# A change to a kernel

A Trainium2 kernel in raw Bass. Each change is traced through the code before it is run; then its result is given, and at the end why.

## The inputs

From the reference program:

~~~python
kernel_name = 'mk_recurrent_d2_jaxref_r8_7e1c09'
~~~

The reference program's inputs, by name, type and shape:

~~~text
L0_attn_x: float32 [8, 512, 128]
L0_attn_wq: float32 [128, 128]
L0_attn_wk: float32 [128, 128]
L0_attn_wv: float32 [128, 128]
L0_attn_wo: float32 [128, 128]
L0_ffn_positions: int32 [128]
L0_ffn_theta: float32 [32]
L0_ffn_gamma1: float32 [128]
L0_ffn_gamma2: float32 [128]
L0_ffn_q_w: float32 [128, 1024]
L0_ffn_q_b: float32 [1024]
L0_ffn_k_w: float32 [128, 1024]
L0_ffn_k_b: float32 [1024]
L0_ffn_v_w: float32 [128, 1024]
L0_ffn_v_b: float32 [1024]
L0_ffn_o_w: float32 [1024, 128]
L0_ffn_o_b: float32 [128]
L0_ffn_router_w: float32 [128, 31]
L0_ffn_router_b: float32 [31]
L0_ffn_sh_w1: float32 [128, 128]
L0_ffn_sh_b1: float32 [128]
L0_ffn_sh_w2: float32 [128, 128]
L0_ffn_sh_b2: float32 [128]
L0_ffn_re_w1: float32 [31, 128, 128]
L0_ffn_re_b1: float32 [31, 128]
L0_ffn_re_w2: float32 [31, 128, 128]
L0_ffn_re_b2: float32 [31, 128]
L1_attn_q_w: float32 [128, 128]
L1_attn_k_w: float32 [128, 128]
L1_attn_v_w: float32 [128, 128]
L1_attn_b_w: float32 [4, 128]
L1_attn_q_cw: float32 [128, 4]
L1_attn_k_cw: float32 [128, 4]
L1_attn_v_cw: float32 [128, 4]
L1_attn_fir_short_w: float32 [4, 32, 5]
L1_attn_fir_long_w: float32 [4, 32, 64]
L1_attn_mlp1_w: float32 [128, 144]
L1_attn_mlp1_b: float32 [128]
L1_attn_mlp2_w: float32 [4, 128]
L1_attn_mlp2_b: float32 [4]
L1_attn_logit_temp: float32 [1]
L1_attn_conv_res_logit: float32 [4]
L1_attn_norm_w: float32 [32]
L1_attn_o_w: float32 [128, 128]
L1_ffn_gate_W: float32 [8, 128]
L1_ffn_W_gate: float32 [8, 512, 128]
L1_ffn_W_up: float32 [8, 512, 128]
L1_ffn_W_down: float32 [8, 128, 512]
~~~

## The kernel

This version passes the check below. Parts that the changes do not touch are left out, as marked.

~~~python
from contextlib import ExitStack
import concourse.bass as bass
from concourse import mybir
import numpy as np
F32 = mybir.dt.float32
BF16 = mybir.dt.bfloat16
ALU = mybir.AluOpType
ACT = mybir.ActivationFunctionType
AX = mybir.AxisListType
P = 128
B, S = 8, 512
NB = S // P
NT = B * NB
NEG = -1.0e30
LN_EPS = 1e-5
H0, D0 = 16, 8
GROUPS_Q = (0, 0, 1, 1, 0, 2)
GROUPS_K = (0, 1, 0, 1, 2, 0)
R0 = len(GROUPS_Q) * D0
H1, D1 = 16, 64
NPAIR = H1 // 2
WCOLS = 2 * P + 4
# ... lines 23 to 28 stand in the diff
        self.eng, self.sem, self.n = eng, sem, 0
    def restart(self):
        self.eng.sem_clear(self.sem)
        self.n = 0
    def __call__(self, ins):
        self.n += 1
        ins.then_inc(self.sem, 1)
        self.eng.wait_ge(self.sem, self.n)
class Signals:
    def __init__(self, nc, ctx, prefix):
        self.nc, self.prefix, self.handles = nc, prefix, []
        ctx.callback(self.close)
    def __call__(self, name):
        self.handles.append(self.nc.alloc_semaphore(self.prefix + name))
# ... lines 43 to 46 left out
def after(eng, sem, count):
    if not isinstance(count, int) or count > 0:
        eng.wait_ge(sem, count)
def bc(ap, n, axis=1):
    u = ap.unsqueeze(axis)
    shape = list(u.shape)
    shape[axis] = n
    return u.to_broadcast(shape)
def prepare(nc, d, st):
    with ExitStack() as ctx:
        sb = lambda name, shape, dt=F32: ctx.enter_context(nc.sbuf_tensor("p_" + name, shape, dt))
        ps = [ctx.enter_context(nc.psum_tensor(f"prep_ps{i}", [P, 512], F32)) for i in range(7)]
        sem = Signals(nc, ctx, "p_")
# ... lines 60 to 83 left out
        parts = [sb(f"parts{i}", [P, 3, S], BF16) for i in range(2)]
        theta = sb("theta", [P, 1])
        sign = sb("sign", [P, 1])
        pos = sb("pos", [P, S])
        ang = sb("ang", [P, S])
# ... lines 89 to 94 stand in the diff
        ms_ready, rms_ready, xf_ready, acc_ready = sem("ms_ready"), sem("rms_ready"), sem("xf_ready"), sem("acc_ready")
        xnT_done, xfT_done, xnT_ready, xfT_ready = sem("xnT_done"), sem("xfT_done"), sem("xnT_ready"), sem("xfT_ready")
        qk_done, v_done, v_ready = sem("qk_done"), sem("v_done"), sem("v_ready")
        prod_ready, rot_ready, high_ready, rest_ready = sem("prod_ready"), sem("rot_ready"), sem("high_ready"), sem("rest_ready")
# ... lines 99 to 105 stand in the diff
                             (st["ident"][:, :], d["ident"]), (st["maskf"][:, 0, :], d["mask_q"]),
                             (st["maskf"][:, 1, :], d["mask_k"]), (theta[:, :], d["theta"]),
                             (sign[:, :], d["sign"]), (st["self"][:, :, :], d["sel"]),
                             (gamma[:, :], d["gamma1"].partition_broadcast(P)),
# ... lines 110 to 115 stand in the diff
                sp.wait_ge(xfT_ready, b + 1)
                sp.dma_start(d["xfT"][b, :, :], xfT[:, :]).then_inc(xfT_stored, 16)
                for i in range(2):
                    sp.wait_ge(low_ready, 2 * b + i + 1)
                    sp.dma_start(d["parts"][i, b, :, :, :].rearrange("t p s -> p t s"),
                                 parts[i][:, :, :]).then_inc(stores, 16)
            load(0, 0)
            load(1, 1)
            with sp.Fori(0, B // 2 - 1) as i:
                for s in range(2):
                    b = i * 2 + s
                    sp.wait_ge(xn_ready, b + 1)
                    load(b + 2, s)
                    store(b)
            store(B - 2)
            store(B - 1)
            sp.wait_ge(stores, 32 * B)
            sp.wait_ge(xfT_stored, 16 * B)
        @block.vector
        def _(v):
# ... lines 136 to 142 stand in the diff
            step(nc.vector.tensor_scalar(ang[:, :], pos[:, :], theta[:, 0:1], None, ALU.mult))
            step(nc.vector.tensor_scalar(turns[:, :], ang[:, :], float(1 / (2 * np.pi)), None, ALU.mult))
            step(nc.vector.tensor_scalar(turns[:, :], turns[:, :], 12582912.0, None, ALU.add))
            step(nc.vector.tensor_scalar(turns[:, :], turns[:, :], 12582912.0, None, ALU.subtract))
            c1 = 6.28125
# ... lines 148 to 158 left out
            step(nc.vector.tensor_tensor(red[:, :], red[:, :], over[:, :], ALU.subtract))
# ... lines 160 to 162 left out
            def norm(b, s):
# ... lines 164 to 173 left out
                step(nc.vector.reciprocal(rstd[:, :], sd[:, :]))
                v.wait_ge(xnT_done, b)
                v.wait_ge(ssq_ready, b)
                for t in range(NB):
                    last = nc.vector.tensor_scalar(xn[:, t, :], xs[s][:, t, :], mv[:, t, 0:1], rstd[:, t:t + 1],
                                                   ALU.subtract, ALU.mult)
# ... lines 180 to 183 left out
                step(nc.vector.reciprocal(rrms[:, :], rms[:, :]))
# ... lines 185 to 191 left out
                nc.vector.tensor_tensor(st["acc"][:, bass.ds(b * NB, NB), :], xf[:, :, :], bc(ob[:, :], NB), ALU.add)\
# ... lines 193 to 208 left out
        def _(g):
            with g.Fori(0, B) as b:
                for i in range(2):
                    g.wait_ge(prod_ready, 2 * b + i + 1)
                    nc.gpsimd.tensor_tensor(rot[i][:, :], t1[i][:, :], t2[i][:, :], ALU.add).then_inc(rot_ready, 1)
                    g.wait_ge(high_ready, 2 * b + i + 1)
                    nc.gpsimd.tensor_tensor(rest[i][:, :], rot[i][:, :], parts[i][:, 0, :], ALU.subtract)\
                        .then_inc(rest_ready, 1)
                    g.wait_ge(mid_ready, 2 * b + i + 1)
                    nc.gpsimd.tensor_tensor(parts[i][:, 2, :], rest[i][:, :], parts[i][:, 1, :], ALU.subtract)\
                        .then_inc(low_ready, 1)
        @block.scalar
        def _(a):
# ... lines 222 to 233 left out
            def copies(b):
                a.wait_ge(xnT_done, b + 1)
                a.wait_ge(v_done, b)
                nc.scalar.copy(xnT[:, :], ps[0][:, :]).then_inc(xnT_ready, 1)
                a.wait_ge(xfT_done, b + 1)
                a.wait_ge(xfT_stored, 16 * b)
                nc.scalar.copy(xfT[:, :], ps[1][:, :]).then_inc(xfT_ready, 1)
                a.wait_ge(v_done, b + 1)
                nc.scalar.copy(st["v0"][:, bass.ds(b * NB, NB), :, 0:D0],
                               ps[6][:, :].rearrange("p (t h e) -> p t h e", t=NB, h=H0)).then_inc(v_ready, 1)
            def split(b):
                a.wait_ge(stores, 32 * b)
                for i in range(2):
                    a.wait_ge(rot_ready, 2 * b + i + 1)
                    nc.scalar.copy(parts[i][:, 0, :], rot[i][:, :]).then_inc(high_ready, 1)
                    a.wait_ge(rest_ready, 2 * b + i + 1)
                    nc.scalar.copy(parts[i][:, 1, :], rest[i][:, :]).then_inc(mid_ready, 1)
            roots(0)
            copies(0)
            with a.Fori(1, B) as b:
                roots(b)
                split(b - 1)
                copies(b)
            split(B - 1)
        @block.tensor
        def _(pe):
            pe.wait_ge(consts_in, 16 * n_consts)
            with pe.Fori(0, B) as b:
                pe.wait_ge(xn_ready, b + 1)
                pe.wait_ge(xnT_ready, b)
                for t in range(NB):
                    last = nc.tensor.transpose(ps[0][:, t * P:(t + 1) * P], xn[:, t, :], st["ident"][:, :])
# ... lines 266 to 275 left out
                    last = nc.tensor.matmul(ps[6][:, t * P:(t + 1) * P], xnT[:, t * P:(t + 1) * P],
                                            w0[:, 4 * P:5 * P], start=True, stop=True)
                last.then_inc(v_done, 1)
                pe.wait_ge(xf_ready, b + 1)
                pe.wait_ge(xfT_ready, b)
# ... lines 281 to 497 stand in the diff
    n_pairs = NPAIR * B
    steps = 3 * n_pairs
    BLOCKS = (((3, 0),), ((2, 0), (0, 3 * P)), ((1, 0),))
    with ExitStack() as ctx:
        sb = lambda name, shape, dt=F32: ctx.enter_context(nc.sbuf_tensor("a1_" + name, shape, dt))
        ps = lambda name, shape: ctx.enter_context(nc.psum_tensor("a1_" + name, shape, F32))
        sem = Signals(nc, ctx, "a1_")
        two = lambda name, shape, dt=F32: [sb(f"{name}{i}", shape, dt) for i in range(2)]
        s_ps = [ps(f"s_ps{i}", [P, 2, 512]) for i in range(2)]
        pt_ps = ps("pt_ps", [P, 2, 512])
        X, Y = ps("x_ps", [P, 512]), ps("y_ps", [P, 512])
# ... lines 509 to 511 left out
        xT = two("xT", [P, S])
        tables = [[sb("cosq", [P, S]), sb("sinq", [P, S])], [st["cos1"], st["sin1"]]]
        qT, kT = two("qT", [P, S]), two("kT", [P, S])
        sw, t1, t2 = two("sw", [P, S]), two("t1", [P, S]), two("t2", [P, S])
        v_ = two("v", [P, NB, 4 * P])
        p = [sb(f"p{i}", [P, 2, 512]) for i in range(4)]
        nmax, den, rden = ([sb(f"{name}{i}", [P, 4]) for i in range(4)] for name in ("nmax", "den", "rden"))
        e = two("e", [P, 2, NB, S])
        cx = sb("cx", [P, NPAIR, S])
        oT = sb("oT", [P, S])
# ... lines 522 to 525 left out
        s_done, max_ready, exp_done, rden_ready = sem("s_done"), sem("max_ready"), sem("exp_done"), sem("rden_ready")
        p_ready, pT_done, e_ready = sem("p_ready"), sem("pT_done"), sem("e_ready")
        ctx_done, cx_ready, o_done, oT_ready = sem("ctx_done"), sem("cx_ready"), sem("o_done"), sem("oT_ready")
        y_done, acc_ready = sem("y_done"), sem("acc_ready")
        block = ctx.enter_context(nc.Block())
        halves = [slice(h * D1, (h + 1) * D1) for h in range(2)]
# ... lines 532 to 548 left out
        def _(pe):
            def project(n, c):
# ... lines 551 to 563 left out
                nc.tensor.matmul(X[:, :], w[:, k, c * P:(c + 1) * P], xT[b % 2][:, :], start=True, stop=True)\
                    .then_inc(qk_done, 1)
            def project_v(i):
# ... lines 567 to 576 left out
                nc.tensor.matmul(X[:, :], xT[b % 2][:, t * P:(t + 1) * P], wv[:, half * 512:(half + 1) * 512],
                                 start=True, stop=True).then_inc(vp_done, 1)
            def scores(g):
                n, out = g // 3, s_ps[g % 2]
                s = n % 2
                pe.wait_ge(rot_ready, 2 * n + 2)
                after(pe, exp_done, g - 1)
                for at, (i, c) in enumerate(BLOCKS[g % 3]):
                    for h, hh in enumerate(halves):
                        nc.tensor.matmul(out[:, h, c:c + width(i)], qT[s][hh, i * P:(i + 1) * P], kT[s][hh, 0:width(i)],
                                         start=(at == 0), stop=False, skip_group_check=True)
                for i, c in BLOCKS[g % 3]:
                    for h in range(2):
                        last = nc.tensor.matmul(out[:, h, c + i * P:c + width(i)], st["identb"][:, :], st["maskb"][:, 0, :],
                                                start=False, stop=True, skip_group_check=True)
                last.then_inc(s_done, 1)
            def transposes(g):
                pe.wait_ge(p_ready, g + 1)
                after(pe, e_ready, g)
                for i, c in BLOCKS[g % 3]:
                    for h in range(2):
                        for j in range(i + 1):
                            at = slice(c + j * P, c + (j + 1) * P)
                            last = nc.tensor.transpose(pt_ps[:, h, at], p[g % 4][:, h, at], st["ident"][:, :])
                last.then_inc(pT_done, 1)
            def values(n):
                k, s = n % NPAIR, (n // 4) % 2
                pe.wait_ge(e_ready, 3 * n + 3)
                pe.wait_ge(v_ready, NB * (n // 4) + NB)
                after(pe, cx_ready, n)
                if k == 0:
                    after(pe, acc_ready, n // NPAIR)
                for j in range(NB):
                    for h, hh in enumerate(halves):
                        at = (n % 4) * P + h * D1
                        last = nc.tensor.matmul(Y[hh, j * P:S], v_[s][:, j, at:at + D1], e[n % 2][:, h, j, j * P:S],
                                                start=(j == 0), stop=(j == NB - 1), skip_group_check=True)
                last.then_inc(ctx_done, 1)
# ... lines 615 to 620 left out
            def by_token(b):
                pe.wait_ge(oT_ready, b + 1)
                for t in range(NB):
                    last = nc.tensor.transpose(Y[:, t * P:(t + 1) * P], oT[:, t * P:(t + 1) * P], st["ident"][:, :])
                last.then_inc(y_done, 1)
# ... lines 626 to 655 left out
        def _(v):
# ... lines 657 to 660 left out
            def rotate(n, c):
# ... lines 662 to 664 left out
                nc.vector.stream_shuffle(sw[c][:, :], X[:, :], [i ^ 1 for i in range(32)]).then_inc(sw_ready, 1)
# ... lines 666 to 671 left out
            def maxima(g):
                v.wait_ge(s_done, g + 1)
                for at, (i, c) in enumerate(BLOCKS[g % 3]):
                    last = nc.vector.tensor_reduce(nmax[g % 4][:, 2 * at:2 * at + 2], s_ps[g % 2][:, :, c:c + width(i)],
                                                   AX.X, ALU.max, negate=True)
                last.then_inc(max_ready, 1)
            def reciprocals(g):
                v.wait_ge(exp_done, g + 1)
                cols = 2 * len(BLOCKS[g % 3])
                nc.vector.reciprocal(rden[g % 4][:, 0:cols], den[g % 4][:, 0:cols]).then_inc(rden_ready, 1)
            def biased(n):
# ... lines 683 to 686 left out
                nc.vector.tensor_scalar(cx[:, k, :], Y[:, :], wo[:, k, P:P + 1], None, ALU.add).then_inc(cx_ready, 1)
            def add(b):
                v.wait_ge(y_done, b + 1)
                at = st["acc"][:, b * NB:(b + 1) * NB, :]
                nc.vector.tensor_tensor(at, at, Y[:, :].rearrange("p (t d) -> p t d", d=P), ALU.add).then_inc(acc_ready, 1)
# ... lines 692 to 715 left out
        def _(gp):
            def rotated(n, c):
                gp.wait_ge(prod_ready, 2 * n + c + 1)
                after(gp, s_done, 3 * (n - 1))
                dst = (qT, kT)[c][n % 2]
                nc.gpsimd.tensor_tensor(dst[:, :], t1[c][:, :], t2[c][:, :], ALU.add).then_inc(rot_ready, 1)
            def scale(g):
                gp.wait_ge(rden_ready, g + 1)
                for at, (i, c) in enumerate(BLOCKS[g % 3]):
                    for h in range(2):
                        piece = p[g % 4][:, h, c:c + width(i)]
# ... lines 727 to 741 left out
        def _(a):
            def exps(g):
                a.wait_ge(max_ready, g + 1)
                after(a, pT_done, g - 3)
                after(a, rden_ready, g - 3)
                for at, (i, c) in enumerate(BLOCKS[g % 3]):
                    for h in range(2):
                        col = slice(2 * at + h, 2 * at + h + 1)
                        last = nc.scalar.activation(p[g % 4][:, h, c:c + width(i)], s_ps[g % 2][:, h, c:c + width(i)], ACT.Exp,
                                                    bias=nmax[g % 4][:, col], accum_out=den[g % 4][:, col])
                last.then_inc(exp_done, 1)
            def keep(g):
# ... lines 754 to 759 left out
                last.then_inc(e_ready, 1)
            def copy_v(i):
                group, t = i // NB, i % NB
                a.wait_ge(vp_done, i + 1)
                after(a, ctx_done, 4 * (group - 1))
                nc.scalar.copy(v_[group % 2][:, t, :], X[:, :]).then_inc(v_ready, 1)
            def copy_o(b):
                a.wait_ge(o_done, b + 1)
                after(a, y_done, b)
                nc.scalar.copy(oT[:, :], Y[:, :]).then_inc(oT_ready, 1)
# ... lines 770 to 782 left out
def route(nc, d, st):
    G = 2 * NB
    rounds = NT // G
    with ExitStack() as ctx:
        sb = lambda name, shape, dt=F32: ctx.enter_context(nc.sbuf_tensor("r_" + name, shape, dt))
        sem = Signals(nc, ctx, "r_")
        psb = lambda name: ctx.enter_context(nc.psum_tensor("r_" + name, [P, 512], F32))
# ... lines 790 to 800 left out
        top, den, rden, vmax, kmax = (sb(n, [P, G]) for n in ("top", "den", "rden", "vmax", "kmax"))
# ... lines 802 to 806 left out
        consts_in, stores, dve = sem("consts_in"), sem("stores"), sem("dve_steps")
# ... lines 808 to 812 left out
        def _(sp):
            for dst, src in ((gamma[:, :], d["gamma2"].partition_broadcast(P)), (wr[:, :], d["router_w"]),
                             (rb[:, :], d["router_b"].partition_broadcast(P)), (down[:, :], d["down"].partition_broadcast(P))):
                sp.dma_start(dst, src).then_inc(consts_in, 16)
# ... lines 817 to 823 left out
            sp.wait_ge(stores, 48 * rounds)
        @block.vector
        def _(v):
            step = Chain(v, dve)
            v.wait_ge(consts_in, 64)
            with v.Fori(0, rounds) as b:
                step.restart()
                at = st["acc"][:, bass.ds(b * G, G), :]
# ... lines 832 to 848 left out
                nc.vector.tensor_tensor(lg[:, :, :], lg[:, :, :], bc(top[:, :], NE, 2), ALU.subtract).then_inc(lg_ready, 1)
# ... lines 850 to 872 left out
                nc.vector.tensor_tensor(lo, rest[:, :, :], mid, ALU.subtract).then_inc(gates_ready, 1)
        @block.scalar
        def _(a):
            with a.Fori(0, rounds) as b:
# ... lines 877 to 889 left out
                nc.scalar.activation(ex[:, :, :], lg[:, :, :], ACT.Exp).then_inc(ex_ready, 1)
# ... lines 891 to 896 left out
        def _(pe):
            pe.wait_ge(consts_in, 64)
# ... lines 899 to 902 left out
                    last = nc.tensor.transpose(bank(anT_ps, t), an[:, t, :], st["ident"][:, :])
# ... lines 904 to 913 left out
                    nc.tensor.transpose(g3_ps[0:3 * NE, 64 * t:64 * t + 64].bitcast(BF16), g3[:, t, :], st["identb"][:, :])
                    last = nc.tensor.transpose(bank(gT_ps, t)[0:NE, :], gates[:, t, :], st["ident"][:, :])
                last.then_inc(gT_done, 1)
def experts(nc, d, st):
    n_exp = NE + 1
    per = 2 * n_exp
    SLOTS = 4
    with ExitStack() as ctx:
        sb = lambda name, shape, dt=F32: ctx.enter_context(nc.sbuf_tensor("x_" + name, shape, dt))
        sem = Signals(nc, ctx, "x_")
        psb = lambda name: ctx.enter_context(nc.psum_tensor("x_" + name, [P, 512], F32))
        two = lambda name, shape, dt=F32: [sb(f"{name}{i}", shape, dt) for i in range(2)]
        h_ps, g_ps, y_ps = ([psb(f"{n}{i}") for i in range(2)] for n in ("h_ps", "g_ps", "y_ps"))
        w = [sb(f"w{c}", [P, 2 * P + 1]) for c in range(SLOTS)]
        b2 = sb("b2", [NE, P])
# ... lines 929 to 938 left out
        consts_in, stores = sem("consts_in"), sem("stores")
# ... lines 940 to 942 left out
        used = [sem(f"used{c}") for c in range(SLOTS)]
# ... lines 944 to 949 left out
        def rounds(eng, unit, head=None, tail=None):
# ... lines 951 to 962 left out
        def wait_used_before(eng, r, i, c, q):
            if c:
                eng.wait_ge(used[c - 1], r * (2 * turns) + i * 2 + (q + 1))
            else:
                eng.wait_ge(used[SLOTS - 1], r * (2 * turns) + i * 2 + (q - 1))
        @block.sync
        def _(sp):
            for dst, src in ((b2[:, :], d["b2"]), (sh_b2[:, :], d["sh_b2"]),
                             (self_[:, :, :], d["sel_e"])):
                sp.dma_start(dst, src).then_inc(consts_in, 16)
            with sp.Fori(0, B // 2) as r:
                sp.wait_ge(y_ready, r * 2)
                for q in range(2):
                    for dst, name in ((anT, "anT"), (g3T, "g3T"), (gT, "gT")):
                        sp.dma_start(dst[q][:, :], d[name][r * 2 + q, :, :]).then_inc(seq_in[q], 16)
# ... lines 978 to 1051 left out
def join0(nc, d, st):
    with ExitStack() as ctx:
        sb = lambda name, shape, dt=F32: ctx.enter_context(nc.sbuf_tensor("j_" + name, shape, dt))
        sem = Signals(nc, ctx, "j_")
        psb = lambda name: ctx.enter_context(nc.psum_tensor("j_" + name, [P, 512], F32))
        y_ps, cT_ps, s_ps, hT_ps = psb("y_ps"), psb("cT_ps"), psb("s_ps"), psb("hT_ps")
# ... lines 1058 to 1065 left out
        y_done, cT_done, s_done, hT_done = sem("y_done"), sem("cT_done"), sem("s_done"), sem("hT_done")
# ... lines 1067 to 1082 left out
                nc.gpsimd.tensor_copy(cs[:, :, :], st["ctx0"][:, bass.ds(b * NB, NB), :]).then_inc(cs_ready, 1)
# ... lines 1084 to 1090 left out
                    last = nc.tensor.transpose(y_ps[:, k * P:(k + 1) * P], yT[:, k * P:(k + 1) * P], st["ident"][:, :])
# ... lines 1092 to 1095 left out
                    last = nc.tensor.transpose(cT_ps[:, k * P:(k + 1) * P], cs[:, k, :], st["ident"][:, :])
# ... lines 1097 to 1106 left out
                    last = nc.tensor.transpose(hT_ps[:, k * P:(k + 1) * P], hs[:, k, :], st["ident"][:, :])
                last.then_inc(hT_done, 1)
        @block.vector
        def _(v):
            step = Chain(v, dve)
            with v.Fori(0, B) as b:
                step.restart()
                at = st["acc"][:, bass.ds(b * NB, NB), :]
# ... lines 1115 to 1154 left out
def project1(nc, d, st):
    with ExitStack() as ctx:
        sb = lambda name, shape, dt=F32: ctx.enter_context(nc.sbuf_tensor("q_" + name, shape, dt))
        sem = Signals(nc, ctx, "q_")
        ps = [ctx.enter_context(nc.psum_tensor(f"q_ps{i}", [P, 512], F32)) for i in range(8)]
# ... lines 1160 to 1176 left out
        consts_in, stores, dve = sem("consts_in"), sem("stores"), sem("dve_steps")
# ... lines 1178 to 1184 left out
        sg_ready, zero = sem("sg_ready"), sem("zero")
# ... lines 1186 to 1217 left out
        def _(pe):
            pe.wait_ge(consts_in, 64)
            with pe.Fori(0, B) as b:
# ... lines 1221 to 1239 left out
                    last = nc.tensor.transpose(ps[7][:, t * P:(t + 1) * P], shT[:, t * P:(t + 1) * P], st["ident"][:, :])
# ... lines 1241 to 1245 left out
                        last = nc.tensor.transpose(ps[4 + i][:, t * P:(t + 1) * P], src[:, t, :], st["ident"][:, :])
# ... lines 1247 to 1249 left out
                for h in range(HL):
                    hh = slice(h * CH, (h + 1) * CH)
# ... lines 1252 to 1256 left out
        def _(v):
# ... lines 1258 to 1260 left out
            with v.Fori(0, B) as b:
# ... lines 1262 to 1295 left out
                heads = lambda ap: ap.rearrange("p (g e) -> p g e", e=CH)
# ... lines 1297 to 1339 left out
def filter_and_solve(nc, d, st):
    per = 8
    n = P // per
    with ExitStack() as ctx:
        sb = lambda name, shape, dt=F32: ctx.enter_context(nc.sbuf_tensor("l_" + name, shape, dt))
        sem = Signals(nc, ctx, "l_")
        ps = [ctx.enter_context(nc.psum_tensor(f"l_ps{i}", [P, 512], F32)) for i in range(2)]
# ... lines 1347 to 1349 left out
        piece = lambda ap, i: ap[:, i * 4:(i + 1) * 4, :].rearrange("p t c -> p (t c)")
# ... lines 1351 to 1372 left out
        def _(pe):
# ... lines 1374 to 1380 left out
            with pe.Fori(0, n // 2) as i:
                for s in range(2):
                    pe.wait_ge(band_in[s], i * 16 + 16)
                    pe.wait_ge(ready, i * 2)
                    for k in range(per):
                        c = i * (2 * per) + (s * per + k)
                        out = ps[s][:, k * NT:(k + 1) * NT]
                        nc.tensor.matmul(out, band[s][:, k, 0:P], tiles[:, :, 1:NB + 1, c], start=True, stop=False,
                                         skip_group_check=True)
# ... lines 1390 to 1416 left out
def scan(nc, d, st):
    with ExitStack() as ctx:
        sb = lambda name, shape, dt=F32: ctx.enter_context(nc.sbuf_tensor("c_" + name, shape, dt))
        sem = Signals(nc, ctx, "c_")
        ps = [ctx.enter_context(nc.psum_tensor(f"c_ps{i}", [P, 512], F32)) for i in range(8)]
# ... lines 1422 to 1426 left out
        at = sb("at", [P, HL, B, P])
# ... lines 1428 to 1431 left out
        consts_in, zero = sem("consts_in"), sem("zero")
# ... lines 1433 to 1462 left out
        def _(pe):
            pe.wait_ge(zero, 1)
            def clear(banks):
                for bank in banks:
                    nc.tensor.matmul(bank[:, :], zeros[0:1, 0:P], zeros[0:1, :], start=True, stop=False,
                                     skip_group_check=True)
# ... lines 1469 to 1568 left out
def gate1(nc, d, st):
    G = NB * HL
    with ExitStack() as ctx:
        sb = lambda name, shape, dt=F32: ctx.enter_context(nc.sbuf_tensor("g_" + name, shape, dt))
        sem = Signals(nc, ctx, "g_")
        ps = [ctx.enter_context(nc.psum_tensor(f"g_ps{i}", [P, 512], F32)) for i in range(8)]
# ... lines 1575 to 1577 left out
        b1 = sb("b1", [P, 1])
        b2 = sb("b2", [P, 4])
# ... lines 1580 to 1589 left out
        top, den, rden, rs = (sb(n, [P, G]) for n in ("top", "den", "rden", "rs"))
        mix, o, on, osq = (sb(n, [P, S]) for n in ("mix", "o", "on", "osq"))
        rt = sb("rt", [P, G])
        oT = sb("oT", [P, S])
        consts_in, zero, dve, act = sem("consts_in"), sem("zero"), sem("dve_steps"), sem("act_steps")
# ... lines 1595 to 1598 left out
        o_ready, osq_ready, ms_ready, rt_ready, on_ready = (sem(n) for n in ("o_ready", "osq_ready", "ms_ready", "rt_ready", "on_ready"))
        oT_done, oT_ready, y_done, y_ready = (sem(n) for n in ("oT_done", "oT_ready", "y_done", "y_ready"))
# ... lines 1601 to 1774 left out
                    last = nc.tensor.transpose(ps[5][:, t * P:(t + 1) * P], on[:, t * P:(t + 1) * P], st["ident"][:, :])
# ... lines 1776 to 1785 left out
def sinkhorn(nc, d, st):
    FOLD = 5
    with ExitStack() as ctx:
        sb = lambda name, shape, dt=F32: ctx.enter_context(nc.sbuf_tensor("k_" + name, shape, dt))
        sem = Signals(nc, ctx, "k_")
        lg_ps, t_ps, m_ps, s_ps = (ctx.enter_context(nc.psum_tensor("k_" + n, [P, 512], F32))
# ... lines 1792 to 1802 left out
        consts_in, lg_done, zero, dve = sem("consts_in"), sem("lg_done"), sem("zero"), sem("dve_steps")
# ... lines 1804 to 1822 left out
                nc.tensor.transpose(t_ps[0:NE2, 0:P], cm[:, :], st["ident"][:, :]).then_inc(cmT_done, 1)
                pe.wait_ge(topb_ready, i + 1)
                nc.tensor.matmul(m_ps[:, 0:NE2], topb[:, :], st["ident"][0:NE2, 0:NE2], start=True, stop=True)\
# ... lines 1826 to 1906 left out
def experts1(nc, d, st):
    F = DF // P
    with ExitStack() as ctx:
        sb = lambda name, shape, dt=F32: ctx.enter_context(nc.sbuf_tensor("f_" + name, shape, dt))
        sem = Signals(nc, ctx, "f_")
        bank = lambda n: ctx.enter_context(nc.psum_tensor("f_" + n, [P, 512], F32))
        g_ps, u_ps, y_ps = ([bank(f"{n}{i}") for i in range(2)] for n in ("g", "u", "y"))
# ... lines 1914 to 2028 left out
        sb = lambda name, shape, dt=F32, c=ctx: c.enter_context(nc.sbuf_tensor(name, shape, dt))
        st = state(nc, ctx)
# ... lines 2031 to 2033 left out
            st["ctx0"] = sb("ctx0", [P, NT, P], F32, c1)
            with ExitStack() as c2:
                st["v0"] = sb("v0", [P, NT, H0, D0 + 1], F32, c2)
# ... lines 2037 to 2107 left out
    same = (q // CH) == (k // CH)
# ... lines 2109 to 2112 left out
    blocks = [mlp1[:, :P].T]
# ... lines 2114 to 2155 left out
~~~

## The check

Each version is built for the chip and then run in the instruction-level simulator with its race detector on. The run must end, and the outputs must be finite and agree with the reference within bounds. A version can fail by a data race, a semaphore race, a deadlock, NaN or inf, wrong values, a read of memory that it has not written, or a refusal by the build. The simulator fills memory that was never written with NaN and refuses most reads of bytes that still belong to an earlier tile. The race detector takes semaphore waits and drains, with what follows from them, as order. Queue order serves between TensorE's matmuls and transposes, except in the row-tile case below; on another engine it does not order a compute instruction's write after an earlier compute instruction's read, whatever the distance. It also counts as data races, when nothing orders them, two engines on one PSUM bank and 32-partition quadrant, reads included; two matmuls from different row tiles of one tiling mode into one bank and quadrant; and two Pool instructions in which different Q7 cores both read or both write the same 16 partitions, the cores being counted from each operand's start partition. A wait on an engine's compute instruction covers its earlier compute instructions. Most reads of SBUF or PSUM bytes last written under another tensor's name are refused, padding included.

## Change 1, to the kernel above

~~~diff
--- before.py
+++ after.py
@@ -23,6 +23,7 @@
 NE, TOPK = 31, 3
 HL, CH, KC, KF, KL = 4, 32, 4, 5, 64
 NE2, DF, TOPK2, SINKHORN, SK_EPS = 8, 512, 2, 20, 0.05
+HALVES = (slice(0, P // 2), slice(P // 2, P))
 WIDTHS = [P * (i + 1) for i in range(NB)]
 class Chain:
     def __init__(self, eng, sem):
@@ -89,6 +90,7 @@
         turns = sb("turns", [P, S])
         red = sb("red", [P, S])
         over = sb("over", [P, S])
+        halves = sb("halves", [P, 3, 2, P])
         xfT_stored = sem("xfT_stored")
         consts_in, x_in = sem("consts_in"), [sem("x_in0"), sem("x_in1")]
         var_ready, sd_ready, xn_ready, ssq_ready = sem("var_ready"), sem("sd_ready"), sem("xn_ready"), sem("ssq_ready")
@@ -99,7 +101,7 @@
         mid_ready, low_ready, stores = sem("mid_ready"), sem("low_ready"), sem("stores")
         red_ready, sin_ready, dve, masks_ready = sem("red_ready"), sem("sin_ready"), sem("dve_steps"), sem("masks_ready")
         block = ctx.enter_context(nc.Block())
-        n_consts = 12
+        n_consts = 12 + 6
         @block.sync
         def _(sp):
             for dst, src in ((w0[:, :], d["w0"]), (c0[:, :], d["cos0"]), (s0[:, :], d["sin0"]),
@@ -110,6 +112,9 @@
                              (ob[:, :], d["o_b"].partition_broadcast(P)),
                              (pos[:, :], d["pos"].partition_broadcast(P))):
                 sp.dma_start(dst, src).then_inc(consts_in, 16)
+            for i, name in enumerate(("ident", "mask_q", "mask_k")):
+                for rows in HALVES:
+                    sp.dma_start(halves[rows, i, :, :], d[name].rearrange("(z r) c -> r z c", z=2)).then_inc(consts_in, 16)
             def load(b, s):
                 sp.dma_start(xs[s][:, :, :], d["x"][b, :, :].rearrange("(t p) d -> p t d", p=P)).then_inc(x_in[s], 16)
             def store(b):
@@ -136,7 +141,7 @@
             step = Chain(v, dve)
             v.wait_ge(consts_in, 16 * n_consts)
             for dst, src in ((st["identb"][:, :], st["ident"][:, :]), (st["maskb"][:, :, :], st["maskf"][:, :, :]),
-                             (st["selb"][:, :, :], st["self"][:, :, :])):
+                             (st["selb"][:, :, :], st["self"][:, :, :]), (st["halfb"][:, :, :, :], halves[:, :, :, :])):
                 last = nc.vector.tensor_copy(dst, src)
             last.then_inc(masks_ready, 1)
             step(nc.vector.memset(st["v0"][:, :, :, :], 1.0))
@@ -281,217 +286,251 @@
                 for t in range(NB):
                     last = nc.tensor.transpose(ps[1][:, t * P:(t + 1) * P], xf[:, t, :], st["ident"][:, :])
                 last.then_inc(xfT_done, 1)
-class Regions:
-    def __init__(self, nc, ctx, name):
-        self.banks = [ctx.enter_context(nc.psum_tensor(f"{name}{i}", [P, 512], F32)) for i in range(8)]
-    def scores(self, r, i):
-        b0, b1, b2 = self.banks[3 * r:3 * r + 3]
-        return (b1[:, 384:512], b2[:, 0:256], b1[:, 0:384], b0[:, :])[i]
-    def shift_rows(self, r):
-        return self.banks[3 * r + 2][0:2, 256:512].bitcast(BF16)
-    def whole(self, r):
-        b0, b1, b2 = self.banks[3 * r:3 * r + 3]
-        return b0[:, :], b1[:, :], b2[:, 0:256]
-E_AT = [0, 512, 1024, 512 + 384]
-def e_cols(j, i):
-    at = E_AT[j] + (i - j) * P
-    return slice(at, at + P)
+E_AT = [0, 640, 1024, 512]
 def attn0(nc, d, st):
-    n_heads = B * H0
-    per = 8
-    n_quads, rounds = n_heads // 4, n_heads // per
+    n_pairs = B * H0 // 2
+    per_seq = H0 // 2
     scale = float(1.0 / np.sqrt(np.float32(D0)))
+    Q_STEPS = (((3, 0),), ((2, 0), (0, 3 * P)), ((1, 0),))
+    K_STEPS = (((0, 0),), ((3, 0), (1, P)), ((2, 0),))
+    E_STEP = (0, 512, 1024)
+    STEP_WIDTH = (512, 512, 256)
+    SHIFT = 32
+    ROWS = 6 * D0 + 2
+    ahead = 2
+    order = [("q", g) for g in range(3 * ahead)]
+    for g in range(3 * n_pairs):
+        if g + 3 * ahead < 3 * n_pairs:
+            order.append(("q", g + 3 * ahead))
+        order.append(("k", g))
+    place = {step: i for i, step in enumerate(order)}
     with ExitStack() as ctx:
         sb = lambda name, shape, dt=F32: ctx.enter_context(nc.sbuf_tensor("a0_" + name, shape, dt))
+        ps = lambda name, shape, dt=F32: ctx.enter_context(nc.psum_tensor("a0_" + name, shape, dt))
         sem = Signals(nc, ctx, "a0_")
-        rg = Regions(nc, ctx, "a0_ps")
-        oT_ps, o_ps = rg.banks[6:8]
-        qs = sb("qs", [P, 2, H0, S], BF16)
-        ks = sb("ks", [P, 2, H0, S], BF16)
-        shift = [sb(f"shift{i}", [P, NB]) for i in range(2)]
-        shift2 = [sb(f"shift2{i}", [P, NB, 2], BF16) for i in range(2)]
-        rows = [sb(f"rows{i}", [2, 512], BF16) for i in range(2)]
-        e = [sb(f"e{i}", [P, 1280]) for i in range(per)]
+        ring = [ps(f"s_ps{i}", [P, 2, 512]) for i in range(3)]
+        rows_ps = ps("rows_ps", [P, 2, 512], BF16)
+        Y = ps("y_ps", [P, 512])
+        qs = sb("qs", [P, 2, per_seq, S], BF16)
+        ks = sb("ks", [P, 2, per_seq, S], BF16)
+        shift = [sb(f"shift{i}", [P, NB, 2]) for i in range(2)]
+        shift2 = [sb(f"shift2{i}", [P, NB, 3 * SHIFT + 2], BF16) for i in range(2)]
+        e = [sb(f"e{i}", [P, 2, 1280]) for i in range(4)]
         vq = [sb(f"vq{i}", [P, NB, 4, 32]) for i in range(2)]
         oT = [sb(f"oT{i}", [P, S]) for i in range(2)]
         rden = [sb(f"rden{i}", [P, NB, 4]) for i in range(2)]
-        zero, vq_zero = sem("zero"), sem("vq_zero")
+        ones_set, vq_zero, shift_zero, rows_zero = sem("ones_set"), sem("vq_zero"), sem("shift_zero"), sem("rows_zero")
         stacks_in = [sem("stacks_in0"), sem("stacks_in1")]
-        s_part, max_ready, high_ready, shift_ready = sem("s_part"), sem("max_ready"), sem("high_ready"), sem("shift_ready")
-        rowsT_done, rows_ready, sT_part, e_part = sem("rowsT_done"), sem("rows_ready"), sem("sT_part"), sem("e_part")
+        s_done, max_ready, high_ready, shift_ready = sem("s_done"), sem("max_ready"), sem("high_ready"), sem("shift_ready")
+        rowsT_done, rows_ready, sT_done, e_ready = sem("rowsT_done"), sem("rows_ready"), sem("sT_done"), sem("e_ready")
         vq_ready, oT_done, oT_ready, o_done = sem("vq_ready"), sem("oT_done"), sem("oT_ready"), sem("o_done")
         rden_ready, o_ready = sem("rden_ready"), sem("o_ready")
         block = ctx.enter_context(nc.Block())
-        def heads(eng, round_):
-            round_(0, True, False)
-            with eng.Fori(1, rounds - 1) as i:
-                round_(i, False, False)
-            round_(rounds - 1, False, True)
+        used = [slice(h * P // 2, h * P // 2 + ROWS) for h in range(2)]
+        shift_rows = [slice(h * P // 2 + SHIFT, h * P // 2 + SHIFT + 2) for h in range(2)]
+        n_loads = 2 * (len(GROUPS_Q) + len(GROUPS_K))
+        def bank_of(kind, g):
+            return ring[place[kind, g] % 3]
+        def wait_bank(eng, kind, g):
+            at = place[kind, g]
+            if at >= 3:
+                was, before = order[at - 3]
+                eng.wait_ge(max_ready if was == "q" else e_ready, before + 1)
         @block.sync
         def _(sp):
-            def load(b, slot):
+            def load(b):
+                slot = b % 2
                 for dst, i, groups in ((qs, 0, GROUPS_Q), (ks, 1, GROUPS_K)):
                     for r, part in enumerate(groups):
-                        sp.dma_start(dst[r * D0:(r + 1) * D0, slot, :, :],
-                                     d["parts"][i, b, part, :, :].rearrange("(h e) s -> e h s", e=D0))\
-                            .then_inc(stacks_in[slot], 16)
-            sp.wait_ge(zero, 2)
-            load(0, 0)
-            load(1, 1)
-            with sp.Fori(1, B // 2) as i:
-                for slot in range(2):
-                    b = 2 * i + slot
-                    sp.wait_ge(sT_part, 3 * H0 * (b - 1))
-                    load(b, slot)
+                        src = d["parts"][i, b, part, :, :].rearrange("(p two e) s -> two e p s", two=2, e=D0)
+                        for h in range(2):
+                            at = h * P // 2 + r * D0 + (0 if r < 4 else 2)
+                            sp.dma_start(dst[at:at + D0, slot, :, :], src[h, :, :, :]).then_inc(stacks_in[slot], 16)
+            load(0)
+            load(1)
+            for b in range(2, B):
+                sp.wait_ge(sT_done, 3 * per_seq * (b - 1))
+                load(b)
         @block.gpsimd
         def _(gp):
-            nc.gpsimd.memset(qs[:, :, :, :], 0.0).then_inc(zero, 1)
-            for s in range(2):
-                last = nc.gpsimd.memset(vq[s][:, :, :, :], 0.0)
+            def clear_rows(b):
+                after(gp, sT_done, 3 * per_seq * (b - 1))
+                for h in range(2):
+                    last = nc.gpsimd.memset(qs[shift_rows[h], b % 2, :, :], 0.0)
+                last.then_inc(rows_zero, 1)
+            clear_rows(0)
+            for h in range(2):
+                last = nc.gpsimd.memset(ks[shift_rows[h], :, :, :], 1.0)
+            last.then_inc(ones_set, 1)
+            for i in range(2):
+                last = nc.gpsimd.memset(shift2[i][:, :, :], 0.0)
+            last.then_inc(shift_zero, 1)
+            for i in range(2):
+                last = nc.gpsimd.memset(vq[i][:, :, :, :], 0.0)
             last.then_inc(vq_zero, 1)
             gp.wait_ge(vq_zero, 1)
-            def copy_v(q, s):
+            def copy_v(q):
                 after(gp, oT_done, q - 1)
                 b, h = q // 4, (q % 4) * 4
-                nc.gpsimd.tensor_copy(vq[s][:, :, :, 0:D0 + 1], st["v0"][:, bass.ds(b * NB, NB), bass.ds(h, 4), :])\
+                nc.gpsimd.tensor_copy(vq[q % 2][:, :, :, 0:D0 + 1], st["v0"][:, b * NB:(b + 1) * NB, h:h + 4, :])\
                     .then_inc(vq_ready, 1)
-            for q in range(2):
-                copy_v(q, q)
-            with gp.Fori(1, n_quads // 2) as i:
-                for s in range(2):
-                    copy_v(2 * i + s, s)
+            for q in range(n_pairs // 2):
+                if q % 4 == 0 and q // 4 + 1 < B:
+                    clear_rows(q // 4 + 1)
+                copy_v(q)
         @block.tensor
         def _(pe):
-            def scores(n, r):
-                b, h = n // H0, n % H0
-                for part, blocks in enumerate(((3,), (2, 0), (1,))):
-                    after(pe, e_part, 3 * (n - 2) + (part + 1))
-                    for i in blocks:
-                        out = rg.scores(r, i)
-                        nc.tensor.matmul(out, qs[:, b % 2, h, i * P:(i + 1) * P], ks[:, b % 2, h, 0:(i + 1) * P],
-                                         start=True, stop=False)
-                        last = nc.tensor.matmul(out[:, i * P:(i + 1) * P], st["identb"][:, :], st["maskb"][:, 0, :],
-                                                start=False, stop=True)
-                    last.then_inc(s_part, 1)
-            def shift_rows(n, r):
+            def masks(out, steps, kind, diagonal):
+                for c, i in steps:
+                    at = c + diagonal(i)
+                    for z in range(2):
+                        for h, hh in enumerate(HALVES):
+                            last = nc.tensor.matmul(out[:, h, at:at + P], st["halfb"][hh, 0, z, :],
+                                                    st["halfb"][hh, kind, z, :], start=False, stop=z == 1,
+                                                    skip_group_check=True)
+                return last
+            def by_query(g):
+                n, k = g // 3, g % 3
+                b, p = n // per_seq, n % per_seq
+                out = bank_of("q", g)
+                if k == 0 and p == 0:
+                    pe.wait_ge(stacks_in[b % 2], (b // 2 + 1) * n_loads * 16)
+                    pe.wait_ge(rows_zero, b + 1)
+                    pe.wait_ge(ones_set, 1)
+                wait_bank(pe, "q", g)
+                for at, (i, c) in enumerate(Q_STEPS[k]):
+                    for h in range(2):
+                        nc.tensor.matmul(out[:, h, c:c + (i + 1) * P], qs[used[h], b % 2, p, i * P:(i + 1) * P],
+                                         ks[used[h], b % 2, p, 0:(i + 1) * P], start=(at == 0), stop=False,
+                                         skip_group_check=True)
+                masks(out, [(c, i) for i, c in Q_STEPS[k]], 1, lambda i: i * P).then_inc(s_done, 1)
+            def turn_shifts(n):
                 pe.wait_ge(shift_ready, n + 1)
+                after(pe, rows_ready, n - 1)
                 for i in range(NB):
-                    last = nc.tensor.transpose(rg.shift_rows(r)[:, i * P:(i + 1) * P], shift2[r][:, i, :],
+                    last = nc.tensor.transpose(rows_ps[0:3 * SHIFT + 2, n % 2, i * P:(i + 1) * P], shift2[n % 2][:, i, :],
                                                st["identb"][:, :])
                 last.then_inc(rowsT_done, 1)
-            def transposed(n, r):
-                b, h = n // H0, n % H0
-                pe.wait_ge(rows_ready, n + 1)
-                for blocks in ((0,), (1, 3), (2,)):
-                    for j in blocks:
-                        out = rg.scores(r, NB - 1 - j)
-                        nc.tensor.matmul(out, ks[:, b % 2, h, j * P:(j + 1) * P], qs[:, b % 2, h, j * P:S],
-                                         start=True, stop=False)
-                        nc.tensor.matmul(out[:, 0:P], st["identb"][:, :], st["maskb"][:, 1, :], start=False, stop=False)
-                        last = nc.tensor.matmul(out, st["selb"][0:2, 0, :], rows[r][:, j * P:S], start=False, stop=True)
-                    last.then_inc(sT_part, 1)
-            def values(q, s):
-                pe.wait_ge(e_part, 12 * q + 12)
+            def by_key(g):
+                n, k = g // 3, g % 3
+                b, p = n // per_seq, n % per_seq
+                out = bank_of("k", g)
+                if k == 0:
+                    pe.wait_ge(rows_ready, n + 1)
+                wait_bank(pe, "k", g)
+                for at, (j, c) in enumerate(K_STEPS[k]):
+                    for h in range(2):
+                        nc.tensor.matmul(out[:, h, c:c + S - j * P], ks[used[h], b % 2, p, j * P:(j + 1) * P],
+                                         qs[used[h], b % 2, p, j * P:S], start=(at == 0), stop=False, skip_group_check=True)
+                masks(out, [(c, j) for j, c in K_STEPS[k]], 2, lambda j: 0).then_inc(sT_done, 1)
+            def values(q):
+                pe.wait_ge(e_ready, 6 * q + 6)
                 pe.wait_ge(vq_ready, q + 1)
-                after(pe, oT_ready, q)
+                after(pe, o_ready, q)
                 for j in range(NB):
                     for k in range(4):
-                        last = nc.tensor.matmul(oT_ps[32 * k:32 * k + 32, j * P:S], vq[s][:, j, k, :],
-                                                e[4 * s + k][:, E_AT[j]:E_AT[j] + S - j * P],
+                        last = nc.tensor.matmul(Y[32 * k:32 * k + 32, j * P:S], vq[q % 2][:, j, k, :],
+                                                e[(2 * q + k // 2) % 4][:, k % 2, E_AT[j]:E_AT[j] + S - j * P],
                                                 start=(j == 0), stop=(j == NB - 1), skip_group_check=True)
                 last.then_inc(oT_done, 1)
-            def by_token(q, s):
+            def by_token(q):
                 pe.wait_ge(oT_ready, q + 1)
-                after(pe, o_ready, q)
                 for t in range(NB):
-                    last = nc.tensor.transpose(o_ps[:, t * P:(t + 1) * P], oT[s][:, t * P:(t + 1) * P], st["ident"][:, :])
+                    last = nc.tensor.transpose(Y[:, t * P:(t + 1) * P], oT[q % 2][:, t * P:(t + 1) * P], st["ident"][:, :])
                 last.then_inc(o_done, 1)
-            def round_(i, first, last):
-                for k in range(per):
-                    n, r, q, s = i * per + k, k % 2, 2 * i + k // 4, k // 4
-                    shift_rows(n, r)
-                    if k == per - 1 and not last:
-                        b = (n + 1) // H0
-                        pe.wait_ge(stacks_in[0], ((b // 2) + 1) * (12 * 16))
-                        pe.wait_ge(stacks_in[1], ((b + 1) // 2) * (12 * 16))
-                    if not (k == per - 1 and last):
-                        scores(n + 1, 1 - r)
-                    transposed(n, r)
-                    if k % 4 == 1 and not (first and s == 0):
-                        values(q - 1, 1 - s)
-                    if k % 4 == 3 and not (first and s == 0):
-                        by_token(q - 1, 1 - s)
-            pe.wait_ge(stacks_in[0], 12 * 16)
-            scores(0, 0)
-            heads(pe, round_)
-            values(n_quads - 1, 1)
-            by_token(n_quads - 1, 1)
+            for g in range(3 * ahead):
+                by_query(g)
+            pe.wait_ge(shift_zero, 1)
+            turn_shifts(0)
+            for g in range(3 * n_pairs):
+                n, k = g // 3, g % 3
+                if g + 3 * ahead < 3 * n_pairs:
+                    by_query(g + 3 * ahead)
+                by_key(g)
+                if k == 0 and n + 1 < n_pairs:
+                    turn_shifts(n + 1)
+                if k == 1 and n % 2 == 0 and n >= 2:
+                    values(n // 2 - 1)
+                if k == 1 and n % 2 == 1 and n >= 3:
+                    by_token(n // 2 - 1)
+            values(n_pairs // 2 - 1)
+            by_token(n_pairs // 2 - 1)
         @block.vector
         def _(v):
-            def maxima(n, r):
+            def maxima(g):
+                n, k = g // 3, g % 3
+                v.wait_ge(s_done, g + 1)
+                if k == 0:
+                    after(v, shift_ready, n - 1)
+                for i, c in Q_STEPS[k]:
+                    last = nc.vector.tensor_reduce(shift[n % 2][:, i, :], bank_of("q", g)[:, :, c:c + (i + 1) * P],
+                                                   AX.X, ALU.max, negate=True)
+                last.then_inc(max_ready, 1)
+            def split(n):
+                v.wait_ge(max_ready, 3 * n + 3)
                 after(v, rowsT_done, n - 1)
-                for part, blocks in enumerate(((3,), (2, 0), (1,))):
-                    v.wait_ge(s_part, 3 * n + (part + 1))
-                    for i in blocks:
-                        last = nc.vector.tensor_reduce(shift[r][:, i:i + 1], rg.scores(r, i), AX.X, ALU.max, negate=True)
-                last.then_inc(max_ready, 1)
-                v.wait_ge(max_ready, n + 1)
-                nc.vector.tensor_copy(shift2[r][:, :, 0], shift[r][:, :]).then_inc(high_ready, 1)
+                high, low = (shift2[n % 2][:, :, SHIFT + i:3 * SHIFT + 2:2 * SHIFT] for i in range(2))
+                nc.vector.tensor_copy(high, shift[n % 2][:, :, :]).then_inc(high_ready, 1)
                 v.wait_ge(high_ready, n + 1)
-                nc.vector.tensor_tensor(shift2[r][:, :, 1], shift[r][:, :], shift2[r][:, :, 0], ALU.subtract)\
-                    .then_inc(shift_ready, 1)
-            def normed(q, s):
+                nc.vector.tensor_tensor(low, shift[n % 2][:, :, :], high, ALU.subtract).then_inc(shift_ready, 1)
+            def normed(q):
                 v.wait_ge(o_done, q + 1)
                 b, h = q // 4, (q % 4) * 4
-                o = o_ps[:, :].rearrange("p (t h e) -> p t h e", t=NB, h=4)
-                nc.vector.reciprocal(rden[s][:, :, :], o[:, :, :, D0]).then_inc(rden_ready, 1)
+                o = Y[:, :].rearrange("p (t h e) -> p t h e", t=NB, h=4)
+                nc.vector.reciprocal(rden[q % 2][:, :, :], o[:, :, :, D0]).then_inc(rden_ready, 1)
                 v.wait_ge(rden_ready, q + 1)
-                out = st["ctx0"][:, bass.ds(b * NB, NB), bass.ds(h * D0, 4 * D0)].rearrange("p t (h e) -> p t h e", h=4)
-                nc.vector.tensor_tensor(out, o[:, :, :, 0:D0], bc(rden[s][:, :, :], D0, 3), ALU.mult).then_inc(o_ready, 1)
-            def round_(i, first, last):
-                for k in range(per):
-                    n, r, q, s = i * per + k, k % 2, 2 * i + k // 4, k // 4
-                    if not (k == per - 1 and last):
-                        maxima(n + 1, 1 - r)
-                    if k % 4 == 3 and not (first and s == 0):
-                        normed(q - 1, 1 - s)
-            nc.vector.memset(ks[:, :, :, :], 0.0).then_inc(zero, 1)
-            maxima(0, 0)
-            heads(v, round_)
-            normed(n_quads - 1, 1)
+                out = st["ctx0"][:, b * NB:(b + 1) * NB, h * D0:(h + 4) * D0].rearrange("p t (h e) -> p t h e", h=4)
+                nc.vector.tensor_tensor(out, o[:, :, :, 0:D0], bc(rden[q % 2][:, :, :], D0, 3), ALU.mult).then_inc(o_ready, 1)
+            v.wait_ge(shift_zero, 1)
+            for n in range(ahead):
+                for k in range(3):
+                    maxima(3 * n + k)
+                split(n)
+            for g in range(3 * n_pairs):
+                n, k = g // 3, g % 3
+                if g + 3 * ahead < 3 * n_pairs:
+                    maxima(g + 3 * ahead)
+                    if k == 2:
+                        split(n + ahead)
+                if k == 1 and n % 2 == 1 and n >= 3:
+                    normed(n // 2 - 1)
+            normed(n_pairs // 2 - 1)
         @block.scalar
         def _(a):
-            def copy_rows(n, r):
+            def copy_rows(n):
                 a.wait_ge(rowsT_done, n + 1)
-                after(a, sT_part, 3 * (n - 1))
-                nc.scalar.copy(rows[r][:, :], rg.shift_rows(r)).then_inc(rows_ready, 1)
-            def exps(n, r, k):
-                at = 0
-                for part, piece in enumerate(rg.whole(r)):
-                    a.wait_ge(sT_part, 3 * n + (part + 1))
-                    nc.scalar.activation(e[k][:, at:at + piece.shape[1]], piece, ACT.Exp, scale=scale).then_inc(e_part, 1)
-                    at += piece.shape[1]
-            def copy_values(q, s):
+                b, p = n // per_seq, n % per_seq
+                for h in range(2):
+                    last = nc.scalar.copy(qs[shift_rows[h], b % 2, p, :], rows_ps[shift_rows[h], n % 2, :])
+                last.then_inc(rows_ready, 1)
+            def exps(g):
+                n, k = g // 3, g % 3
+                a.wait_ge(sT_done, g + 1)
+                if k == 0:
+                    after(a, oT_done, n // 2 - 1)
+                at, w = E_STEP[k], STEP_WIDTH[k]
+                nc.scalar.activation(e[n % 4][:, :, at:at + w], bank_of("k", g)[:, :, 0:w], ACT.Exp, scale=scale)\
+                    .then_inc(e_ready, 1)
+            def copy_values(q):
                 a.wait_ge(oT_done, q + 1)
                 after(a, o_done, q - 1)
-                nc.scalar.copy(oT[s][:, :], oT_ps[:, :]).then_inc(oT_ready, 1)
-            def round_(i, first, last):
-                for k in range(per):
-                    n, r, q, s = i * per + k, k % 2, 2 * i + k // 4, k // 4
-                    copy_rows(n, r)
-                    if k % 4 == 0:
-                        after(a, oT_done, q - 1)
-                    exps(n, r, k)
-                    if k % 4 == 2 and not (first and s == 0):
-                        copy_values(q - 1, 1 - s)
-            heads(a, round_)
-            copy_values(n_quads - 1, 1)
+                nc.scalar.copy(oT[q % 2][:, :], Y[:, :]).then_inc(oT_ready, 1)
+            copy_rows(0)
+            for g in range(3 * n_pairs):
+                n, k = g // 3, g % 3
+                exps(g)
+                if k == 0 and n + 1 < n_pairs:
+                    copy_rows(n + 1)
+                if k == 1 and n % 2 == 0 and n >= 2:
+                    copy_values(n // 2 - 1)
+            copy_values(n_pairs // 2 - 1)
 def state(nc, ctx):
     sb = lambda name, shape, dt=F32: ctx.enter_context(nc.sbuf_tensor(name, shape, dt))
     return {
         "ident": sb("ident", [P, P]), "identb": sb("identb", [P, P], BF16),
         "maskf": sb("maskf", [P, 2, P]), "maskb": sb("maskb", [P, 2, P], BF16),
         "self": sb("self", [4, 2, P]), "selb": sb("selb", [4, 2, P], BF16),
+        "halfb": sb("halfb", [P, 3, 2, P], BF16),
         "sin1": sb("sin1", [P, S]), "cos1": sb("cos1", [P, S]),
     }
 def attn1(nc, d, st):
~~~

### Trace

1. The diff, hunk by hunk.
- `HALVES`: partitions 0:64 and 64:128.
- `halves` in `prepare`: fp32 [128,3,2,128].
- `n_consts` goes from 12 to 18.
- Six new DMAs into `halves`, on `consts_in`.
- One more Vector copy, `halves` to `st["halfb"]`.
- `attn0` rewritten: two heads per step on row tiles 0 and 64; PSUM `ring` of three [128,2,512] tensors, `rows_ps` bf16, `Y`; loops unrolled; full memsets of `qs` and `ks` removed, and with them `sp.wait_ge(zero, 2)`; shift rows placed inside `qs`/`ks`.
- `state` gains `halfb`, bf16 [128,3,2,128].

2. `prepare`. 3 names × 2 halves = 6 DMAs, so 18 × 16 = 288 matches the wait. Source `(z r) c -> r z c` is [64,2,128], matching `halves[rows, i, :, :]`; all bytes get written. The copy follows `v.wait_ge(consts_in, 16 * n_consts)`.

3. PSUM space: ring 3 × 2 banks = 6; `rows_ps` 2 × 512 × 2 B = one bank; `Y` one bank. Total 8. SBUF: `qs`+`ks` shrink from 64 to 32 KiB; `e` stays 40 KiB.

4. Who writes the rows in `used` (0:50 and 64:114)? `at` for r = 0..5 gives 0, 8, 16, 24, 34, 42, so loads cover 0:32 and 34:50, plus 64 for h = 1. Rows 32:34 and 96:98 of `ks` come from the memset to 1.0, both slots; those of `qs` from `clear_rows`. The rows are disjoint from the DMA rows, so the dropped `zero` wait is not needed. `n_loads` = 24 equals 2 × 6 × 2 DMAs. `by_query` waits `stacks_in`, `rows_zero ≥ b+1`, `ones_set`. The reload for b = 2 waits `sT_done ≥ 24`, after the last `by_key` of sequence 0. No unwritten read.

5. Masks. `halfb[hh,0,z,:]` is rows z·64.. of the identity, `halfb[hh,kind,z,:]` the same rows of the mask; summing z = 0, 1 gives the full mask. Head h always writes bank h of the ring tensor from row tile h, so no two row tiles share a bank within a step. With `start=(at == 0)`, the second block finds its bits cleared and overwrites, as the Trainium skill page "PSUM — Partial Sum Buffer" states for disjoint columns. K step 1: j = 3 at columns 0:128, j = 1 at 128:512, so `e` offsets 512 and 640 equal `E_AT[3]`, `E_AT[1]`. Values are consistent.

6. Ring order. Places: q0..q5 at 0..5, then q(g+6) at 6+2g and k(g) at 7+2g. Place 6 (q6) waits on q3: `max_ready ≥ 4`. Place 7 (k0) waits `max_ready ≥ 5`; place 10 (q8) waits on k0: `e_ready ≥ 1`. One increment per g on both semaphores, so bank reuse is ordered. In the tail only k steps remain and each waits `e_ready` of three places earlier.

7. `shift`/`shift2`. `maxima` with k = 0 waits `shift_ready ≥ n-1`, the end of `split(n-2)`, the last reader of that slot. `split(n)` waits `rowsT_done ≥ n-1`, the transposes of n-2. Columns: `high` 32, 96; `low` 33, 97; after the transpose these are partitions 32:34 and 96:98, as `shift_rows`. Closed.

8. `rows_ps` is one bank; slot `n % 2` is its lower or upper 1 KiB. Writer: `turn_shifts(n)`, partitions 0:98, all four quadrants. Reader: `copy_rows(n)` on Scalar, quadrants 1 and 3. The check counts two engines on one bank and quadrant as a race, whatever the columns. Question: is `turn_shifts(n+1)` ordered after `copy_rows(n)`? Its own wait, `after(pe, rows_ready, n - 1)`, gives only `rows_ready ≥ n`, copy n-1. But the loop runs `by_key(g)` first, and with k = 0 that holds `pe.wait_ge(rows_ready, n + 1)`: copy n is complete before `turn_shifts(n+1)` issues. For n = 0: `by_key(0)` waits `rows_ready ≥ 1`, then `turn_shifts(1)`. `copy_rows(n+1)` waits `rowsT_done ≥ n+2`. Access alternates strictly; this suspicion is closed by that wait.

9. `copy_rows(n)` writes `qs[shift_rows, b%2, p, :]`, read earlier by `by_query` of pair n. It waits `rowsT_done ≥ n+1`; `turn_shifts(n)` follows `by_query(3n..3n+2)` on TensorE and waited `shift_ready`, behind `s_done ≥ 3n+3`. Against `clear_rows(b)`: `by_query` waited `rows_zero ≥ b+1` earlier in that chain. `clear_rows(b)` for b ≥ 2 waits `sT_done ≥ 24(b-1)`, after the last `by_key` of b-2, which followed every copy of that sequence.

10. Pool neighbours. `clear_rows` writes `qs[32:34]` then `qs[96:98]`: different 16-partition groups. Then `ks[32:34]`, `ks[96:98]` follow without a wait. All four start at their own partition and are served by the first core as the check counts. Next comes `memset(shift2[0])` over partitions 0:128, where group 32:48 belongs to core 2 and group 96:112 to core 6. No Pool wait lies between `memset(ks[shift_rows[h], ...], 1.0)` and `memset(shift2[i], 0.0)`: `then_inc(ones_set, 1)` is waited on only by TensorE. So core 0 writes partitions 32:34 and core 2 writes the same 16-partition group, in two unordered Pool instructions. The Trainium skill page "GPSIMD Engine Reference" states that consecutive Pool instructions are no barrier between cores. The check's rule names partitions, not bytes: different Q7 cores both writing the same 16 partitions, counted from each operand's start. The tensors differ, yet the rule as stated is met. The same recurs: `clear_rows(1)` (start 32, 96) is followed by `copy_v(0)`, writing `vq[0]` on all partitions, with `after(gp, oT_done, -1)` emitting no wait; `after(gp, sT_done, 0)` emits none either. This holds on every schedule.

11. `Y` shared. `values(q)` waits `o_ready ≥ q` (`normed(q-1)` done); `copy_values(q)` waits `oT_done`; `by_token(q)` waits `oT_ready ≥ q+1`; `normed` waits `o_done`. A strict chain. `e[n % 4]`: `exps` at k = 0 waits `oT_done ≥ n//2 - 1`; n = 4 needs `values(0)`, the reader of `e[0]`, `e[1]`.

12. Deadlock. `values(0)` at g = 7 needs `e_ready ≥ 6`, available after `exps(5)`. `normed(0)` at Vector g = 10 follows `maxima(16)`; TensorE issues q16, k10, then `by_token(0)`, which needs `copy_values(0)` at Scalar g = 7. `clear_rows(2)` at q = 4 waits `sT_done ≥ 24` (g = 23), needed by q48 at g = 42; `values(4)` comes at g = 31, after it. `copy_v(3)` waits `oT_done ≥ 2` at g = 13. No cycle. Transposes to `rows_ps` are bf16 with even, aligned runs; Scalar copies keep the start partition.

13. Weighing. Counts, PSUM banks, written rows and values hold. The one open item is step 10: Pool memsets starting at partitions 32 and 96 stand unordered beside full-partition Pool writes, at the very start of `attn0`. The uncertainty is whether the rule fires on disjoint tensors; as worded it goes by partitions. The forecast is a data race on the Pool engine.

Verdict before the run: it fails with a data race (chance of passing: 35 in 100).

### Result

The version failed with a data race.

~~~text
RaceCondition: Serialization hazard (Pool instruction with Q7 core 0 writing SBUF partitions 32-47 then Pool instruction with Q7 core 2 writing SBUF partitions 32-47): the earlier instruction is Pool instruction #63 and engine Pool is only synchronized with Pool instructions through #60 when the current instruction issues; two Q7 cores both reading, or both writing, the same 16 SBUF partitions at the same time can corrupt data and hang the Pool engine (seen on trn2 hardware). Make the Pool engine wait for the earlier instruction's completion before it issues the current one.
Earlier instruction:
I-807 :  PL Memset out=[dt.bfloat16@a0_ks_set+262144:[[8192, 2], [1, 8192]]] mode=Const constant=16256 
Current instruction:
I-809 :  PL Memset out=[dt.bfloat16@a0_shift20_set:[[392, 128], [1, 392]]] mode=Const constant=0 
~~~

## Trying a fix

Step 10 found this: I-807 is the `ks[32:34]` memset (#63, core 0), I-809 `memset(shift2[0])` (core 2). Its `clear_rows(1)` before `copy_v(0)` needs a wait too. The reverse pair, `copy_v(3)` before `clear_rows(2)`, is also open. Each change of core needs a Pool completion wait.

~~~diff
--- before.py
+++ after.py
@@ -359,8 +359,10 @@
                     last = nc.gpsimd.memset(qs[shift_rows[h], b % 2, :, :], 0.0)
                 last.then_inc(rows_zero, 1)
+                gp.wait_ge(rows_zero, b + 1)
             clear_rows(0)
             for h in range(2):
                 last = nc.gpsimd.memset(ks[shift_rows[h], :, :, :], 1.0)
             last.then_inc(ones_set, 1)
+            gp.wait_ge(ones_set, 1)
             for i in range(2):
                 last = nc.gpsimd.memset(shift2[i][:, :, :], 0.0)
@@ -377,4 +379,5 @@
             for q in range(n_pairs // 2):
                 if q % 4 == 0 and q // 4 + 1 < B:
+                    after(gp, vq_ready, q)
                     clear_rows(q // 4 + 1)
                 copy_v(q)
~~~

Every switch between a memset starting at partition 32 or 96 and a full-partition Pool instruction now has a completion wait. `rows_zero` reaches `b + 1` with `clear_rows(b)`, `ones_set` reaches 1, and `vq_ready` reaches q after `copy_v(q - 1)`, so the Pool waits only on instructions already issued and no cycle arises. No space is added. The remaining risk is a second fault in the rewritten `attn0`, behind the first message; the counts recounted there hold. Chance of passing: 80 in 100.

The patched version passed the check.

The run confirms that the waits clear the reported race and bring no deadlock; the patched version was not run on a chip. It cures the fault, with all memsets kept on Pool, and gives up overlap of Q7 cores at each fence. The wait after `clear_rows(0)` is more than needed: core 0 also serves the `ks` memsets, and the `ones_set` wait covers both. That fence could stand in the loop only. No hunk was tested alone.

## Why change 1 failed

The rule comes from the check and from the message: two different Q7 cores may not both read, or both write, the same 16 partitions unordered, whatever the tensors, and cores are counted from each operand's start. Here both write. Before the change, the Pool memsets of `qs` and `vq` and the copies of `copy_v` all started at partition 0, so each core kept to its own 16 partitions. The message reports corruption and hangs on trn2.

The trace in hindsight. Step 10 decided it, and the result settles the doubt of step 13: the rule fires on disjoint tensors.

Step 6 is false in "each waits `e_ready` of three places earlier". k187 stands at place 379 and place 376 is q191, so it waits `max_ready ≥ 192`. Bank reuse stays ordered.

Step 10 missed the reverse pair, `copy_v(3)` then `clear_rows(2)`: `sT_done ≥ 24` is met at g = 23, while `vq_ready ≥ 4` is first awaited by `values(3)` at g = 25. The patched version orders it; its failure was not run.

Step 2 left the order from the `halfb` copy to its readers in `attn0` to left-out lines.

To carry over. When a change adds Pool instructions whose operand starts at a partition such as 32 or 96, list the Pool reads and writes before and after them, count cores from each operand's start, and look for a Pool wait that covers the earlier instruction wherever different cores both read, or both write, one 16-partition group, even in different tensors.
